# A change to a kernel

A Trainium2 kernel in Tile. Each change is traced through the code before it is run; then its result is given, and at the end why.

## The inputs

From the reference program:

~~~python
kernel_name = 'mk_xattn_ffn_d1_seqx_r4_fa3e8d'
~~~

The reference program's inputs, by name, type and shape:

~~~text
x: float32 [8, 256, 512]
fside_S2_0: float32 [256]
ctx_2048: float32 [8, 256, 512]
L0_xattn_k: float32 [32, 512]
L0_ffn_gate_w: float32 [8, 512]
L0_ffn_shared_wg: float32 [704, 512]
L0_ffn_shared_wu: float32 [704, 512]
L0_ffn_shared_wd: float32 [512, 704]
L0_ffn_exp_wg: float32 [8, 352, 512]
L0_ffn_exp_wu: float32 [8, 352, 512]
L0_ffn_exp_wd: float32 [8, 512, 352]
~~~

## The kernel

This version passes the check below.

~~~python
from contextlib import ExitStack
import concourse.bass as bass
import concourse.tile as tile
from concourse import mybir
from concourse.masks import make_identity
from concourse._compat import with_exitstack
F32 = mybir.dt.float32
I32 = mybir.dt.int32
AF = mybir.ActivationFunctionType
ALU = mybir.AluOpType
AX = mybir.AxisListType
PE = mybir.EngineType.PE
P = 128
B, D, L = 8, 256, 512
NH = 8
H = D // NH
NT = 16
R = D // NT
NTOK = NT * P
NLB = L // P
NCHUNK = 4
TPC = NT // NCHUNK
TC = TPC * P
NEXP = 8
FF = 352
F_TILES = [(0, 128), (128, 128), (256, 96)]
SFF = 2 * FF
NSF = 6
LAST = SFF % P
NGU = 2 * NLB * FF
NWD = len(F_TILES) * L
NBLK = 2 * NTOK // P + NEXP - 1
CPE = NTOK // P
NSURE = NBLK - 3
Q = 32
NQ = P // Q
HP = P // 2
SIN, SOUT = (0, 1, 0, 1), (0, 1, 1, 0)
BIN = (2, 3, 0, 1)
STRAIGHT, TURNED = (6, 7, 2, 3, 2, 5, 4), (4, 5, 3, 2)
TZ = [(d, d - 1) for d in STRAIGHT] + [(d - 1, d) for d in TURNED] + [(1, 0), (0, 1)]
NTZ = len(TZ) * HP
TZ_AT = {(0, 3): 0, (2, 3): 2, (0, 1): 3, (0, 2): 5, (1, 3): 7, (1, 2): 9}
TZ_10, TZ_01 = 11, 12
EPS = 1e-5
CTXBUFS, TZBUFS = 5, 3
WARM = 6
SCALE = 2.5
@with_exitstack
def tile_xattn_moe(
    ctx: ExitStack,
    tc: tile.TileContext,
    x: bass.AP,
    xv: bass.AP,
    cT: bass.AP,
    toep: bass.AP,
    skip: bass.AP,
    gwT: bass.AP,
    sgu: bass.AP,
    sd: bass.AP,
    egu: bass.AP,
    ed: bass.AP,
    out: bass.AP,
):
    nc = tc.nc
    V, G, A, T, S = nc.vector, nc.gpsimd, nc.scalar, nc.tensor, nc.sync
    ctx.enter_context(tc.manual_schedule())
    PS = bass.MemoryType.PSUM
    def pool(name, bufs=1, stack=ctx, **kw):
        return stack.enter_context(tc.tile_pool(name=name, bufs=bufs, **kw))
    shared_scope, conv_scope, ps_scope = ExitStack(), ExitStack(), ExitStack()
    const = pool("const")
    small = pool("small", 2)
    dram = pool("dram", space=bass.MemoryType.DRAM)
    rows = pool("rows", 4)
    shp = pool("shp", stack=shared_scope)
    cvp = pool("cvp", 3, stack=conv_scope, side="right")
    ps_acc = pool("ps_acc", 3, stack=ps_scope, space=PS)
    ps_tp = pool("ps_tp", 2, stack=ps_scope, space=PS)
    x1, x2, ctxT, tzs = {}, {}, {}, {}
    def load_tile(t):
        if t < NT:
            x1[t] = cvp.tile([P, L], F32, tag="x1", name=f"x1_{t}")
            S.dma_start(out=x1[t], in_=xv[t])
            ctxT[t] = cvp.tile([P, NLB + 2, B, R], F32, tag="ctx", name=f"ctxT_{t}", bufs=CTXBUFS)
            S.dma_start(out=ctxT[t], in_=cT[t])
    def load_residual(t):
        if 0 <= t < NT:
            x2[t] = shp.tile([P, L], F32, tag="x2", name=f"x2_{t}", bufs=9)
            S.dma_start(out=x2[t], in_=x[t])
    def load_toeplitz(h):
        if h < H:
            tzs[h] = cvp.tile([P, NTZ], F32, tag="tz", name=f"tz_{h}", bufs=TZBUFS)
            S.dma_start(out=tzs[h], in_=toep[h])
    load_tile(0)
    load_toeplitz(0)
    load_tile(1)
    load_toeplitz(1)
    ones = const.tile([P, P], F32, name="ones")
    G.memset(ones, 1.0)
    filler = rows.tile([P, 2 * P], F32, tag="xg", name="filler")
    G.memset(filler, 0.0)
    ident = const.tile([P, P], F32, name="ident")
    make_identity(nc, ident)
    skip_sb = const.tile([P, D], F32, name="skip_sb")
    S.dma_start(out=skip_sb, in_=skip.partition_broadcast(P))
    gw_sb = const.tile([P, NLB, 32], F32, name="gw_sb")
    G.memset(gw_sb, 0.0)
    S.dma_start(out=gw_sb[:, :, :NEXP], in_=gwT.rearrange("(k p) e -> p k e", p=P))
    load_tile(2)
    rank = const.tile([P, NEXP], F32, name="rank")
    base = const.tile([P, NEXP], F32, name="base")
    for e in range(NEXP):
        G.memset(rank[:, e : e + 1], float(NEXP - e))
        G.memset(base[:, e : e + 1], float(NTOK * e))
    upper = const.tile([P, P], F32, name="upper")
    G.memset(upper, 1.0)
    G.affine_select(
        out=upper,
        in_=upper,
        pattern=[[1, P]],
        compare_op=ALU.is_gt,
        fill=0.0,
        base=0,
        channel_multiplier=-1,
    )
    def iota(name, n, step, mult, base=0, dtype=F32):
        t = const.tile([P, n], dtype, name=name)
        G.iota(
            t,
            pattern=[[step, n]],
            base=base,
            channel_multiplier=mult,
            allow_small_or_imprecise_dtypes=True,
        )
        return t
    tokoff = iota("tokoff", NT, P, 1, base=-NTOK)
    lane = iota("lane", 1, 0, 1)
    blockno = iota("blockno", NBLK, 1, 0)
    thresh = iota("thresh", CPE, P, 0)
    quarter = const.tile([P, 1], F32, name="quarter")
    for q in range(NQ):
        G.memset(quarter[q * Q : (q + 1) * Q], float(q))
    place = const.tile([P, NEXP], F32, name="place")
    G.tensor_copy(place, base)
    xn_d = dram.tile([NTOK + P, L], F32, name="xn_d")
    xv_d = [dram.tile([P, L], F32, name=f"xv_d{t}") for t in range(NT)]
    NCOL = NEXP * CPE
    table = dram.tile([P * NCOL, 2], F32, name="table")
    zero = rows.tile([P, L], F32, tag="xg", name="zero")
    G.memset(zero, 0.0)
    S.dma_start(out=table.rearrange("(p c) f -> p (c f)", p=P), in_=zero[:, : 2 * NCOL])
    S.dma_start(out=xn_d[NTOK:, :], in_=zero)
    S.dma_start(out=out[NTOK:, :], in_=zero)
    entries = const.tile([P, NCHUNK, TPC, 2, 2], F32, name="entries")
    masks = []
    for n in range(2):
        G.tensor_copy(
            entries[:, :, :, n, 0], tokoff.rearrange("p (c i) -> p c i", c=NCHUNK)
        )
        masks.append(const.tile([P, 2 * TPC + 1, NEXP], F32, name=f"mask{n}"))
        G.memset(masks[n], 0.0)
    wsh = shp.tile([P, NLB, 2 * SFF], F32, name="wsh")
    wshd = shp.tile([P, NSF, L], F32, name="wshd")
    def load_shared():
        S.dma_start(out=wsh, in_=sgu)
        S.dma_start(
            out=wshd[:, : NSF - 1], in_=sd[: (NSF - 1) * P].rearrange("(t p) d -> p t d", p=P)
        )
        for half in range(2):
            S.dma_start(
                out=wshd[half * LAST : (half + 1) * LAST, NSF - 1], in_=sd[(NSF - 1) * P :]
            )
    def stats(mv, n, src):
        st = small.tile([P, V.BN_STATS_DIM], F32, tag="st", name=f"st{n}")
        V.bn_stats(st, src)
        V.bn_aggr(mv, st)
    eps = const.tile([P, 1], F32, name="eps")
    G.memset(eps, EPS)
    def root(n, var, scale):
        r = small.tile([P, 1], F32, tag="rstd", name=f"rstd{n}", bufs=3)
        A.activation(r, var, AF.Sqrt, scale=scale, bias=eps)
        return r
    def sums_of(src, scratch, n):
        mean = small.tile([P, 1], F32, tag="mean", name=f"mean{n}")
        var = small.tile([P, 1], F32, tag="var", name=f"var{n}")
        A.activation(scratch, src, AF.Identity, accum_out=mean)
        A.mul(mean, mean, -1.0 / L)
        A.activation(scratch, src, AF.Square, bias=mean, accum_out=var)
        return mean, root(n, var, 1.0 / L)
    def bias_of(n, mean, r):
        nb = small.tile([P, 1], F32, tag="nb", name=f"nb{n}", bufs=3)
        A.mul(nb, mean, r)
        return r, nb
    def rstd_of(mv, n):
        r = root(n, mv[:, 1:2], 1.0)
        V.reciprocal(r, r)
        nb = small.tile([P, 1], F32, tag="nb", name=f"nb{n}", bufs=3)
        V.scalar_tensor_tensor(nb, mv[:, 0:1], -1.0, r, ALU.mult, ALU.mult)
        return r, nb
    def normed(xn, src, rb):
        A.activation(xn, src, AF.Identity, scale=rb[0], bias=rb[1])
    def transposed(dst, src, n):
        pt = ps_tp.tile([P, NLB, P], F32, tag="tp", name=f"pt{n}")
        for k in range(NLB):
            T.transpose(pt[:, k, :], src[:, k * P : (k + 1) * P], ident)
        A.copy(dst, pt)
    vT, convT, xfT, xn1, xn2 = {}, {}, {}, {}, {}
    def make_vT(t):
        vT[t] = cvp.tile([P, NLB, B, R], F32, tag="vT", name=f"vT_{t}")
        transposed(vT[t].rearrange("p k b r -> p k (b r)"), xn1.pop(t), f"v_{t}")
    xq = {}
    def quarters(key, rows_d):
        xq[key] = cvp.tile([P, NQ, P], F32, tag="xq", name=f"xq_{key[0]}{key[1]}", bufs=3)
        for q in range(NQ):
            S.dma_start(
                out=xq[key][q * Q : (q + 1) * Q],
                in_=rows_d[:, q * P : (q + 1) * P].rearrange("(c b) m -> b c m", b=Q),
            )
    def squares_T(dst, key):
        V.transpose(
            dst.rearrange("p k (c b) -> p c k b", b=Q),
            xq.pop(key).rearrange("p c (k a) -> p c k a", a=Q),
        )
    ahead = {}
    def first_sums(t):
        if t >= NT:
            return
        xn1[t] = cvp.tile([P, NQ, NLB, Q], F32, tag="xn1", name=f"xn1_{t}", bufs=2)
        ahead[t] = sums_of(x1[t], xn1[t].rearrange("p s k a -> p (s k a)"), f"1_{t}")
    def first_norm(t):
        mean, r = ahead.pop(t)
        V.reciprocal(r, r)
        rb = bias_of(f"1_{t}", mean, r)
        xn = xn1.pop(t)
        normed(xn, x1.pop(t).rearrange("p (k s a) -> p s k a", s=NQ, a=Q), rb)
        A.dma_start(out=xv_d[t], in_=xn.rearrange("p s k a -> p (s k a)"))
    def square_vT(t):
        vT[t] = cvp.tile([P, NLB, B, R], F32, tag="vT", name=f"vT_{t}")
        squares_T(vT[t].rearrange("p k b r -> p k (b r)"), ("v", t))
    def second_norm(t, rb):
        xn = cvp.tile([P, L], F32, tag="xn2", name=f"xn2_{t}", bufs=2)
        normed(xn, x2[t], rb)
        A.dma_start(out=xn_d[t * P : (t + 1) * P, :], in_=xn)
        if t < NT - 1:
            return
        xn2[t] = cvp.tile([P, NLB, NQ, Q], F32, tag="xn1", name="xn2_kqa", bufs=2)
        A.copy(xn2[t], xn.rearrange("p (q k a) -> p k q a", q=NQ, a=Q))
    def xfT_of(t):
        c, i = divmod(t, TPC)
        if i == 0:
            xfT[c] = shp.tile([P, NLB, TPC, P], F32, tag="xfT", name=f"xfT_{c}", bufs=2)
        return xfT[c][:, :, i, :]
    def square_xfT(t):
        squares_T(xfT_of(t), ("f", t))
    def make_xfT(t):
        transposed(xfT_of(t), xn2.pop(t).rearrange("p k q a -> p (k q a)"), f"f_{t}")
    kvs = {}
    def head_cols(h):
        t, hh = divmod(h, 2)
        return t, slice(hh * NH, (hh + 1) * NH)
    def make_kv(h):
        if h >= H:
            return
        t, cols = head_cols(h)
        kv = cvp.tile([P, NLB, B, NH, NH], F32, tag="kv", name=f"kv_{h}")
        for mb in range(NLB):
            at = BIN.index(mb)
            G.tensor_tensor(
                kv[:, mb],
                vT[t][:, at, :, cols].unsqueeze(2).to_broadcast([P, B, NH, NH]),
                ctxT[t][:, at, :, cols].unsqueeze(3).to_broadcast([P, B, NH, NH]),
                ALU.mult,
            )
        kvs[h] = kv
    def conv_products(h):
        kv, tz = kvs.pop(h).rearrange("p k b j i -> p k (b j i)"), tzs.pop(h)
        pss = [
            ps_acc.tile([P, 2, B, NH, NH], F32, tag="acc", name=f"cv_{h}_{n}") for n in range(2)
        ]
        banks = [pss[lb // 2][:, lb % 2].rearrange("p b j i -> p (b j i)") for lb in range(NLB)]
        half = slice(0, HP), slice(HP, P)
        whole = slice(0, P)
        left = [[lb + 1] * 2 for lb in range(NLB)]
        def product(lb, mb, at, rows, cols):
            here = [n for n in range(2) if cols.start <= n * HP < cols.stop]
            first = left[lb][here[0]] == lb + 1
            for n in here:
                left[lb][n] -= 1
            T.matmul(
                banks[lb][cols],
                lhsT=tz[rows, at * HP : (at + len(here)) * HP],
                rhs=kv[rows, mb],
                start=first,
                stop=left[lb][here[0]] == 0,
            )
        def diagonal():
            for lb in range(NLB):
                product(lb, lb, TZ_01 if SIN[lb] else TZ_10, whole, half[1 - SOUT[lb]])
            for lb in range(NLB):
                product(lb, lb, TZ_10 if SIN[lb] else TZ_01, half[SIN[lb]], half[SOUT[lb]])
        if h == 0:
            order = [(0, 1), (0, 2), (0, 3), (1, 2), (1, 3), None, (2, 3)]
        else:
            order = [None, (0, 1), (0, 2), (1, 2), (0, 3), (1, 3), (2, 3)]
        for pair in order:
            if pair is None:
                diagonal()
            else:
                mb, lb = pair
                product(lb, mb, TZ_AT[pair], whole, whole)
        return pss
    def weigh(h, n, ps):
        t, cols = head_cols(h)
        if h % 2 == 0 and n == 0:
            convT[t] = cvp.tile([P, NLB, B, R], F32, tag="conv", name=f"convT_{t}")
        prod = cvp.tile([P, 2 * B, NH, NH], F32, tag="prod", name=f"prod_{h}_{n}", bufs=1)
        two = slice(2 * n, 2 * n + 2)
        V.tensor_tensor(
            prod,
            ps.rearrange("p k b j i -> p (k b) j i"),
            ctxT[t][:, 2 + 2 * n : 4 + 2 * n, :, cols]
            .rearrange("p k b i -> p (k b) i")
            .unsqueeze(2)
            .to_broadcast([P, 2 * B, NH, NH]),
            ALU.mult,
        )
        V.tensor_reduce(
            convT[t][:, two, :, cols].rearrange("p k b j -> p (k b) j"), prod, AX.X, ALU.add
        )
    skips, sums = {}, {}
    BY_HEAD = "p k b (h i) -> p (k b h) i"
    def skip_products(t):
        if t >= NT:
            return
        s = cvp.tile([P, NLB, B, R], F32, tag="skip", name=f"skip_{t}")
        G.tensor_tensor(s, vT[t], ctxT[t][:, :NLB], ALU.mult)
        flat = s.rearrange("p k b r -> p (k b) r")
        G.tensor_tensor(
            flat,
            flat,
            skip_sb[:, t * R : (t + 1) * R].unsqueeze(1).to_broadcast([P, NLB * B, R]),
            ALU.mult,
        )
        skips[t] = s
    def skip_sum(t):
        if t >= NT:
            return
        n = 2 * B * 2
        sums[t] = small.tile([P, 3 * n], F32, tag="w", name=f"w_{t}")
        V.tensor_reduce(
            sums[t][:, : 2 * n], skips[t].rearrange(BY_HEAD, i=NH), AX.X, ALU.add
        )
    def skip_turn(t):
        if t >= NT:
            return
        n = 2 * B * 2
        for half in range(2):
            A.copy(
                sums[t][half * HP : (half + 1) * HP, 2 * n :],
                sums[t][(1 - half) * HP : (2 - half) * HP, :n],
            )
    def skip_spread(t):
        if t >= NT:
            return
        G.tensor_tensor(
            skips[t].rearrange(BY_HEAD, i=NH),
            ctxT[t][:, 2:].rearrange(BY_HEAD, i=NH),
            sums.pop(t)[:, 2 * B * 2 :].unsqueeze(2).to_broadcast([P, NLB * B * 2, NH]),
            ALU.mult,
        )
    def add_skip(t):
        V.tensor_tensor(convT[t], convT[t], skips.pop(t), ALU.add)
    res = {}
    def residual_T(t):
        pt = ps_tp.tile([P, NLB, P], F32, tag="tp", name=f"ptr_{t}")
        for k in range(NLB):
            T.transpose(pt[:, k, :], convT[t][:, k].rearrange("p b r -> p (b r)"), ident)
        res[t] = pt
    def add_residual(t):
        V.tensor_tensor(x2[t], x2[t], res.pop(t).rearrange("p k l -> p (k l)"), ALU.add)
    lg, plT, picks = {}, {}, {}
    scatters = []
    def route_logits(c):
        pl = ps_tp.tile([P, TC], F32, tag="tp", name=f"pl_{c}")
        for k in range(NLB):
            T.matmul(
                pl[32 * k : 32 * (k + 1)],
                lhsT=gw_sb[:, k, :],
                rhs=xfT[c][:, k].rearrange("p i t -> p (i t)"),
                start=True,
                stop=True,
            )
        lg[c] = small.tile([P, TC], F32, tag="lg", name=f"lg_{c}")
        A.copy(lg[c], pl)
    def route_T(c):
        plT[c] = ps_tp.tile([P, TPC, P], F32, tag="tp", name=f"plT_{c}")
        for i in range(TPC):
            T.transpose(plT[c][:, i, :], lg[c][:, i * P : (i + 1) * P], ident)
    shape = [P, TPC, NEXP]
    def along(t):
        return t.unsqueeze(2).to_broadcast(shape)
    def route_scores(c):
        logit = small.tile(shape, F32, tag="logit", name=f"logit_{c}")
        V.tensor_reduce(
            logit,
            plT[c].rearrange("p i (k e) -> p i e k", k=NLB)[:, :, :NEXP, :],
            AX.X,
            ALU.add,
        )
        A.activation(plT[c][:, :, :NEXP], logit, AF.Sigmoid)
    def route_pick(c):
        def rt(name, s=shape, dtype=F32):
            return small.tile(s, dtype, tag=name, name=f"{name}_{c}")
        ps = plT.pop(c)
        def pt(n, m=NEXP):
            return ps[:, :, 32 * n : 32 * n + m]
        score, left, key = pt(0), pt(1), pt(2)
        best = rt("best", [P, TPC])
        top, sel = [], []
        for n in range(2):
            src = left if n else score
            top.append(rt(f"top{n}", [P, TPC]))
            sel.append(rt(f"sel{n}"))
            V.tensor_reduce(top[n], src, AX.X, ALU.max)
            V.tensor_tensor(key, src, along(top[n]), ALU.is_equal)
            V.tensor_tensor(key, key, rank.unsqueeze(1).to_broadcast(shape), ALU.mult)
            V.tensor_reduce(best, key, AX.X, ALU.max)
            V.tensor_tensor(sel[n], key, along(best), ALU.is_equal)
            if n == 0:
                V.scalar_tensor_tensor(left, sel[0], -2.0, score, ALU.mult, ALU.add)
        second, den = pt(3, 1)[:, :, 0], ps[:, :, 3 * 32 + 1]
        V.tensor_reduce(second, left, AX.X, ALU.max)
        V.tensor_tensor(den, top[0], second, ALU.add)
        V.tensor_scalar(den, den, 1e-20, 1.0 / SCALE, ALU.add, ALU.mult)
        V.reciprocal(den, den)
        entry = entries[:, c]
        for n in range(2):
            V.tensor_tensor(entry[:, :, n, 1], top[n], den, ALU.mult)
        mask = masks[c % 2]
        V.tensor_tensor(key, key, along(best), ALU.is_equal)
        V.tensor_tensor(mask[:, TPC : 2 * TPC], sel[0], key, ALU.add)
        picks[c] = (sel, entry, mask)
    ranks = {}
    def route_ranks(c):
        _, _, mask = picks[c]
        ps = ps_tp.tile([P, TPC + 1, NEXP], F32, tag="tp", name=f"rk_{c}")
        for n in range(TPC + 1):
            T.matmul(
                ps.rearrange("p i e -> p (i e)"),
                lhsT=ones if n else upper,
                rhs=mask[:, TPC - n : 2 * TPC + 1 - n].rearrange("p i e -> p (i e)"),
                start=(n == 0),
                stop=(n == TPC),
            )
        ranks[c] = ps
    def route_places(c):
        def rt(name, s=shape, dtype=F32):
            return small.tile(s, dtype, tag=name, name=f"{name}_{c}")
        sel, entry, _ = picks.pop(c)
        ps = ranks.pop(c)
        pos = ps[:, :TPC]
        V.tensor_tensor(pos, pos, place.unsqueeze(1).to_broadcast(shape), ALU.add)
        V.tensor_tensor(place, place, ps[:, TPC], ALU.add)
        for n in range(2):
            at, to = rt("at"), rt(f"to{n}", [P, TPC], I32)
            V.tensor_tensor(at, pos, sel[n], ALU.mult)
            with nc.allow_low_precision(reason="whole numbers below 2**14"):
                V.tensor_reduce(to, at, AX.X, ALU.add)
            for i in range(TPC):
                ins = G.indirect_dma_start(
                    out=table,
                    out_offset=bass.IndirectOffsetOnAxis(ap=to[:, i : i + 1], axis=0),
                    in_=entry[:, i, n, :],
                    in_offset=None,
                    bounds_check=P * NCOL - 1,
                    oob_is_err=True,
                )
                tc.declare_no_dep(ins.ins, group="table", reason="no two rows have one place")
                tc.add_to_no_dep_group("table", ins.ins)
                scatters.append(ins)
    hTs = {}
    owed = []
    def up_step(c, ft):
        if ft == 0:
            hTs[c] = shp.tile([P, NSF, TC], F32, tag="hT", name=f"hT_{c}")
        rhs = [xfT[c][:, k].rearrange("p i t -> p (i t)") for k in range(NLB)]
        pair = ps_acc.tile([P, 2, TC], F32, tag="acc", name=f"gu_{c}_{ft}")
        def product(n, m0, m):
            ps = pair[:, n]
            for k in range(NLB):
                T.matmul(
                    ps, lhsT=wsh[:, k, m0 : m0 + m], rhs=rhs[k], start=(k == 0), stop=(k == NLB - 1)
                )
            return ps
        if ft < NSF - 1:
            w = P
            g = product(0, ft * 2 * P, P)
            u = product(1, ft * 2 * P + P, P)
        else:
            w = LAST
            g = product(0, ft * 2 * P, 2 * w)
            u = g[w:]
        sg = shp.tile([P, TC], F32, tag="sg", name=f"sg_{c}_{ft}", bufs=2)
        A.activation(sg[:w], g[:w], AF.Sigmoid)
        def rest():
            V.tensor_tensor(sg[:w], sg[:w], g[:w], ALU.mult)
            if ft < NSF - 1:
                V.tensor_tensor(hTs[c][:, ft, :], sg, u, ALU.mult)
                return
            for half in range(2):
                V.tensor_tensor(
                    by_half(hTs[c][half * w : (half + 1) * w, ft], half),
                    by_half(sg[:w], half),
                    by_half(u, half),
                    ALU.mult,
                )
        owed.append(rest)
    def by_half(a, half):
        return a.rearrange("p (i h t) -> p i h t", h=2, t=P)[:, :, half]
    pair, both = [], []
    def down_step(c, i):
        t = c * TPC + i
        if i % 2 == 0:
            both.append(ps_acc.tile([P, 2, L], F32, tag="acc", name=f"dn_{t}"))
        ps = both[-1][:, i % 2]
        for ft in range(NSF - 1):
            T.matmul(
                ps,
                lhsT=hTs[c][:, ft, i * P : (i + 1) * P],
                rhs=wshd[:, ft, :],
                start=(ft == 0),
                stop=False,
            )
        pair.append((t, ps))
        if i % 2 == 0:
            return
        for half, (tt, pp) in enumerate(pair):
            at = slice(half * LAST, (half + 1) * LAST)
            j = tt - c * TPC
            T.matmul(
                pp,
                lhsT=hTs[c][at, NSF - 1, j * P : (j + 1) * P],
                rhs=wshd[at, NSF - 1, :],
                start=False,
                stop=True,
            )
        ready = pair[:]
        pair.clear()
        def rest():
            for tt, pp in ready:
                V.tensor_tensor(x2[tt], pp, x2[tt], ALU.add)
                S.dma_start(out=out[tt * P : (tt + 1) * P, :], in_=x2[tt])
        owed.append(rest)
    steps = []
    for c in range(NCHUNK):
        steps += [(8 * c + 10, up_step, c, ft) for ft in range(NSF)]
        steps += [(8 * c + 10, down_step, c, i) for i in range(TPC)]
    def settle():
        while owed:
            owed.pop(0)()
    def block_experts():
        def g(name, s, dtype=F32):
            return const.tile(s, dtype, name=name)
        V.tensor_tensor(place, place, base, ALU.subtract)
        full = g("full", [P, NEXP, CPE])
        V.tensor_tensor(
            full,
            place.unsqueeze(2).to_broadcast([P, NEXP, CPE]),
            thresh.unsqueeze(1).to_broadcast([P, NEXP, CPE]),
            ALU.is_gt,
        )
        nblk = g("nblk", [P, NEXP])
        V.tensor_reduce(nblk, full, AX.X, ALU.add)
        V.tensor_scalar_max(nblk, nblk, 1.0)
        ends = g("ends", [P, NEXP])
        V.tensor_copy(ends[:, 0:1], nblk[:, 0:1])
        for e in range(1, NEXP):
            V.tensor_tensor(ends[:, e : e + 1], ends[:, e - 1 : e], nblk[:, e : e + 1], ALU.add)
        gap = g("gap", [P, NEXP])
        V.tensor_scalar(gap, nblk, -1.0, float(CPE), ALU.mult, ALU.add)
        full_k = [P, NBLK, NEXP - 1]
        past = g("past", full_k)
        V.tensor_tensor(
            past,
            blockno.unsqueeze(2).to_broadcast(full_k),
            ends[:, : NEXP - 1].unsqueeze(1).to_broadcast(full_k),
            ALU.is_ge,
        )
        ek = g("ek", [P, NBLK], I32)
        with nc.allow_low_precision(reason="whole numbers below 8"):
            V.tensor_reduce(ek, past, AX.X, ALU.add)
        V.tensor_tensor(
            past, past, gap[:, : NEXP - 1].unsqueeze(1).to_broadcast(full_k), ALU.mult
        )
        col = g("col", [P, NBLK])
        V.tensor_reduce(col, past, AX.X, ALU.add)
        V.tensor_tensor(col, col, blockno, ALU.add)
        pick = g("pick", [P, NBLK])
        V.tensor_scalar(pick, col, lane, None, ALU.is_equal)
        used = g("used", [P, 1], I32)
        V.tensor_copy(used, ends[:, NEXP - 1 :])
        return ek, pick, used
    def load_table():
        tab = const.tile([P, P, 2], F32, name="tab")
        ins = S.dma_start(
            out=tab.rearrange("p b f -> p (b f)"),
            in_=table.rearrange("(p b) f -> p (b f)", b=P),
        )
        for s in scatters:
            tc.add_manual_dep(
                ins.ins,
                s.ins.name,
                mybir.DependencyInfo(mybir.DependencyClass.Sync, mybir.DependencyReason.DATA),
                reason="the table's rows come from all of them",
            )
        return tab
    def slots(tab, pick):
        def g(name, s, dtype=F32):
            return const.tile(s, dtype, name=name)
        by_quarter = g("by_quarter", [P, NQ, NQ, Q])
        V.tensor_copy(
            by_quarter,
            tab[:, :, 0]
            .rearrange("p (c b) -> p c b", b=Q)
            .unsqueeze(2)
            .to_broadcast([P, NQ, NQ, Q]),
        )
        ps = ps_tp.tile([P, 2 + NQ, NBLK], F32, tag="tp", name="slots_ps")
        for f in range(2):
            T.matmul(ps[:, f, :], lhsT=tab[:, :, f], rhs=pick, start=True, stop=True)
        for c in range(NQ):
            T.matmul(
                ps[:, 2 + c, :],
                lhsT=by_quarter[:, c].rearrange("p q b -> p (q b)"),
                rhs=pick,
                start=True,
                stop=True,
            )
        spare = g("spare", [P, NBLK])
        V.tensor_scalar(spare, ps[:, 0, :], 0.0, lane, ALU.is_equal, ALU.mult)
        row = g("row", [P, NBLK], I32)
        V.scalar_tensor_tensor(row, ps[:, 0, :], float(NTOK), spare, ALU.add, ALU.add)
        gate = g("gate", [P, NBLK])
        V.tensor_copy(gate, ps[:, 1, :])
        src = g("src", [P, NQ, NBLK], I32)
        for c in range(NQ):
            V.tensor_scalar_add(spare, ps[:, 2 + c, :], float(NTOK))
            V.tensor_scalar(src[:, c], spare, float(NQ), quarter, ALU.mult, ALU.add)
        return src, row, gate
    def first_of_all(t):
        mv = small.tile([P, V.BN_AGGR_DIM], F32, tag="mv", name=f"mvp_{t}")
        stats(mv, f"p_{t}", x1[t])
        xn1[t] = cvp.tile([P, L], F32, tag="xn1", name=f"xn1_{t}", bufs=2)
        normed(xn1[t], x1.pop(t), rstd_of(mv, f"p_{t}"))
    first_of_all(0)
    warm = ps_acc.tile([P, 2, L], F32, tag="acc", name="warm")[:, 0, : 2 * P]
    for _ in range(WARM):
        T.matmul(warm, lhsT=ones, rhs=filler, start=True, stop=True)
    make_vT(0)
    make_kv(0)
    first_of_all(1)
    skip_products(0)
    make_kv(1)
    todo = iter(steps)
    done = 0
    def step():
        nonlocal done
        _, f, *a = next(todo)
        f(*a)
        done += 1
    for h in range(H):
        t, odd = divmod(h, 2)
        load_toeplitz(h + 2)
        if not odd:
            load_tile(t + 3)
            load_residual(t - 1)
        elif t == NT - 1:
            load_residual(t)
        if h == 3:
            load_shared()
        if not odd:
            first_sums(t + 2)
        elif t + 2 < NT:
            first_norm(t + 2)
            quarters(("v", t + 2), xv_d[t + 2])
        c, r = divmod(h - 10, 8)
        if c >= 0 and r == 2:
            route_scores(c)
        settle()
        pss = conv_products(h)
        weigh(h, 0, pss[0])
        if odd and t > 0:
            add_residual(t - 1)
            mv = small.tile([P, V.BN_AGGR_DIM], F32, tag="mv", name=f"mv_{h}")
            stats(mv, f"2_{t}", x2[t - 1])
            rt = root(f"2_{t}", mv[:, 1:2], 1.0)
            V.reciprocal(rt, rt)
            nb = small.tile([P, 1], F32, tag="nb", name=f"nb2_{t}", bufs=3)
            V.tensor_scalar(nb, mv[:, 0:1], rt, -1.0, ALU.mult, ALU.mult)
            second_norm(t - 1, (rt, nb))
            quarters(("f", t - 1), xn_d[(t - 1) * P : t * P, :])
        if not odd and t > 0:
            add_skip(t - 1)
            if t + 1 < NT:
                square_vT(t + 1)
            if t > 1:
                square_xfT(t - 2)
        if c >= 0:
            if r == 2:
                route_pick(c)
            if r == 4:
                route_places(c)
        weigh(h, 1, pss[1])
        if odd or h == 0:
            skip_sum(t + odd)
            skip_turn(t + odd)
        if h == 0:
            make_vT(1)
        if not odd:
            skip_spread(t)
        make_kv(h + 2)
        if not odd:
            skip_products(t + 1)
        while done < min((h - 9) * 5 // 4, len(steps)) and steps[done][0] <= h:
            settle()
            step()
        if not odd and t > 0:
            residual_T(t - 1)
        if c >= 0:
            if r == 0:
                route_logits(c)
            if r == 1:
                route_T(c)
            if r == 3:
                route_ranks(c)
    last_t, last_c = NT - 1, NCHUNK - 1
    settle()
    add_skip(last_t)
    square_xfT(last_t - 1)
    step()
    residual_T(last_t)
    settle()
    add_residual(last_t)
    mv = small.tile([P, V.BN_AGGR_DIM], F32, tag="mv", name="mv_last")
    stats(mv, "2_last", x2[last_t])
    second_norm(last_t, rstd_of(mv, "_last"))
    step()
    make_xfT(last_t)
    conv_scope.close()
    wgu_pool = pool("wgu", side="right", reuse_waits="tile")
    wgu_sb = wgu_pool.tile([P, NEXP, NGU], F32, name="wgu_sb")
    for e in range(NEXP):
        S.dma_start(out=wgu_sb[:, e], in_=egu[e])
    step()
    assert done == len(steps) - NSF - TPC
    route_logits(last_c)
    settle()
    step()
    route_T(last_c)
    route_scores(last_c)
    route_pick(last_c)
    settle()
    step()
    route_ranks(last_c)
    route_places(last_c)
    ek, pick, used = block_experts()
    tab = load_table()
    settle()
    for _ in range(3):
        step()
        settle()
    src, row, gate = slots(tab, pick)
    step()
    settle()
    xn_q = xn_d.rearrange("t (q l) -> (t q) l", q=NQ)
    xgs, xTs, eks = {}, {}, {}
    def gather(k):
        if k >= NBLK:
            return
        xgs[k] = rows.tile([P, NQ, P], F32, tag="xg", name=f"xg_{k}")
        for c in range(NQ):
            G.indirect_dma_start(
                out=xgs[k][:, c, :],
                out_offset=None,
                in_=xn_q,
                in_offset=bass.IndirectOffsetOnAxis(ap=src[:, c, k : k + 1], axis=0),
                bounds_check=(NTOK + P) * NQ - 1,
                oob_is_err=True,
            )
    def load_ek(k):
        if k < NBLK:
            eks[k] = nc.values_load(
                ek[0:1, k : k + 1], engines=[PE], min_val=0, max_val=min(k, NEXP - 1),
                skip_runtime_bounds_check_because="a block's expert is a count of at most seven",
            )
    def block_T(k):
        if k >= NBLK:
            return
        xTs[k] = rows.tile([P, NLB, NQ, Q], F32, tag="xT", name=f"xT_{k}", bufs=3)
        V.transpose(
            xTs[k].rearrange("p k c b -> p c k b"),
            xgs.pop(k).rearrange("p c (k a) -> p c k a", a=Q),
        )
    AHEAD = 2
    for k in range(AHEAD + 2):
        gather(k)
    for k in range(AHEAD):
        load_ek(k)
    for k in range(TPC):
        step()
        settle()
        if k <= AHEAD:
            block_T(k)
    ps_scope.close()
    shared_scope.close()
    wd_pool = pool("wd", reuse_waits="tile")
    wd_sb = wd_pool.tile([P, NEXP, NWD], F32, name="wd_sb")
    for e in range(NEXP):
        wde = wd_sb[:, e].rearrange("p (t d) -> p t d", d=L)
        S.dma_start(
            out=wde[:, 0:2, :], in_=ed[e, 0 : 2 * P].rearrange("(t p) d -> p t d", p=P)
        )
        S.dma_start(out=wde[: FF - 2 * P, 2, :], in_=ed[e, 2 * P : FF])
    blk = pool("blk", 3, reuse_waits="tile")
    ps_b = pool("ps_b", 2, space=PS, reuse_waits="tile")
    NF = len(F_TILES)
    hs, hTb = {}, {}
    def block_up(k, last):
        n = min(k + 1, NEXP)
        ps = ps_b.tile([P, 2, L], F32, tag="up", name=f"up_{k}")
        wk = wgu_sb[:, :n].rearrange("p e f -> p (e f)")
        for m in range(2):
            for j in range(NLB):
                T.matmul(
                    ps[:, m, :FF],
                    lhsT=xTs[k][:, j].rearrange("p c b -> p (c b)"),
                    rhs=wk[:, bass.ds(eks[k] * NGU + (m * NLB + j) * FF, FF)],
                    start=(j == 0),
                    stop=(j == NLB - 1),
                )
        hk = blk.tile([P, FF], F32, tag="h", name=f"h_{k}")
        A.activation(hk, ps[:, 0, :FF], AF.Sigmoid)
        V.tensor_tensor(hk, hk, ps[:, 0, :FF], ALU.mult)
        xTs.pop(k)
        if not last:
            V.tensor_tensor(hk, hk, ps[:, 1, :FF], ALU.mult)
            hs[k] = hk
            return
        hp = blk.tile([P, NF, NQ, Q], F32, tag="hp", name=f"hp_{k}", bufs=1)
        for q0, q1, n in ((0, NQ - 1, NF), (NQ - 1, NQ, NF - 1)):
            squares = slice(q0 * NF * Q, (q0 * NF + (q1 - q0) * n) * Q)
            V.tensor_tensor(
                hp[:, :n, q0:q1].rearrange("p t q a -> p q t a"),
                hk[:, squares].rearrange("p (q t a) -> p q t a", t=n, a=Q),
                ps[:, 1, squares].rearrange("p (q t a) -> p q t a", t=n, a=Q),
                ALU.mult,
            )
        hs[k] = hp
    def last_hT(k):
        hp = hs.pop(k).rearrange("p t q a -> p (t q a)")
        pt = ps_b.tile([P, NF, P], F32, tag="dn", name=f"hT_ps_{k}")
        hT = blk.tile([P, NF, NQ, Q], F32, tag="hT", name=f"hTb_{k}")
        for ft, (f0, fw) in enumerate(F_TILES):
            T.transpose(pt[:fw, ft], hp[:, f0 : f0 + fw], ident)
        A.copy(hT[:, : NF - 1].rearrange("p t c b -> p t (c b)"), pt[:, : NF - 1])
        V.tensor_copy(hT[:fw, NF - 1].rearrange("p c b -> p (c b)"), pt[:fw, NF - 1])
        hTb[k] = hT
    def block_hT(k):
        hk = hs.pop(k)
        hT = blk.tile([P, NF, NQ, Q], F32, tag="hT", name=f"hTb_{k}")
        for c in range(NQ):
            for q in range(NQ):
                n = min(NF, FF // Q - q * NF)
                V.transpose(
                    hT[q * Q : (q + 1) * Q, :n, c],
                    hk[c * Q : (c + 1) * Q, q * NF * Q : (q * NF + n) * Q].rearrange(
                        "p (t a) -> p t a", a=Q
                    ),
                )
        hTb[k] = hT
    def block_down(k):
        n = min(k + 1, NEXP)
        ps = ps_b.tile([P, L], F32, tag="dn", name=f"y_{k}")
        wk = wd_sb[:, :n].rearrange("p e f -> p (e f)")
        hT = hTb.pop(k)
        for ft, (_, fw) in enumerate(F_TILES):
            T.matmul(
                ps,
                lhsT=hT[:fw, ft].rearrange("p c b -> p (c b)"),
                rhs=wk[:fw, bass.ds(eks[k] * NWD + ft * L, L)],
                start=(ft == 0),
                stop=(ft == NF - 1),
            )
        y = blk.tile([P, L], F32, tag="y", name=f"ys_{k}", bufs=3)
        A.activation(y, ps, AF.Copy, scale=gate[:, k : k + 1])
        G.indirect_dma_start(
            out=out,
            out_offset=bass.IndirectOffsetOnAxis(ap=row[:, k : k + 1], axis=0),
            in_=y,
            in_offset=None,
            bounds_check=NTOK + P - 1,
            oob_is_err=True,
            compute_op=ALU.add,
        )
    def blocks(first, end):
        for k in range(first, end):
            if k + AHEAD < end:
                load_ek(k + AHEAD)
                if k > first:
                    block_T(k + AHEAD)
            if k + AHEAD + 2 < end:
                gather(k + AHEAD + 2)
            if k < end - 1:
                block_up(k, False)
                block_hT(k)
                if k - 2 >= first:
                    block_down(k - 2)
            else:
                block_down(k - 2)
                block_up(k, True)
                block_down(k - 1)
                last_hT(k)
                block_down(k)
    more = nc.values_load(
        used[0:1, 0:1], min_val=NEXP, max_val=NBLK,
        skip_runtime_bounds_check_because="the rows fill at most so many blocks",
    )
    blocks(0, NSURE)
    with tc.If(more > NSURE):
        for k in range(NSURE, NBLK):
            gather(k)
        for k in range(NSURE, NBLK):
            block_T(k)
            if k < NSURE + AHEAD:
                load_ek(k)
        blocks(NSURE, NBLK)
def _orders():
    import numpy as np
    l = np.arange(L).reshape(NLB, 2, HP)
    ins = [l[mb, ::-1] if SIN[mb] else l[mb] for mb in BIN]
    outs = [l[lb, ::-1] if SOUT[lb] else l[lb] for lb in range(NLB)]
    return [np.concatenate(o).reshape(L) for o in (ins, outs)]
def _laid_out(a):
    import numpy as np
    def by_quarter(w):
        return w.reshape(NQ, NLB, Q, -1).transpose(1, 0, 2, 3).reshape(L, -1)
    _, outs = _orders()
    a = {n: v[..., outs] if v.shape[-1] == L and n != "L0_xattn_k" else v for n, v in a.items()}
    a["L0_ffn_shared_wd"], a["L0_ffn_exp_wd"] = (
        a["L0_ffn_shared_wd"][outs],
        a["L0_ffn_exp_wd"][:, outs],
    )
    ins = np.argsort(outs)[_orders()[0]]
    lag = np.arange(HP)[None, :] - np.arange(HP)[:, None]
    padded = np.concatenate([np.zeros((H, P), np.float32), a["L0_xattn_k"]], axis=1)
    toep = np.concatenate(
        [
            np.concatenate([padded[:, P + d * HP + lag] for d in above_below], axis=1)
            for above_below in TZ
        ],
        axis=2,
    )
    x = a["x"].reshape(B, NT, R, L).transpose(1, 0, 2, 3).reshape(NT, P, L)
    c = a["ctx_2048"].reshape(B, NT, R, L)
    c = np.concatenate([c[..., ins], c[..., 2 * P :]], axis=-1).reshape(B, NT, R, NLB + 2, P)
    g, u = a["L0_ffn_shared_wg"].T, a["L0_ffn_shared_wu"].T
    cols = [w[:, f : f + P] for f in range(0, SFF, P) for w in (g, u)]
    sgu = np.concatenate(cols, axis=1)
    sgu = by_quarter(sgu).reshape(NLB, P, 2 * SFF).transpose(1, 0, 2)
    gu = np.stack([a["L0_ffn_exp_wg"], a["L0_ffn_exp_wu"]], axis=1)
    gu = gu.reshape(NEXP, 2, FF, NQ, NLB, Q).transpose(0, 3, 5, 1, 4, 2)
    nf = len(F_TILES)
    squares = [q * nf + t for t in range(nf) for q in range(NQ) if q * nf + t < FF // Q]
    order = [s * Q + a for s in squares for a in range(Q)]
    return {
        "x": x,
        "xv": x[..., ins],
        "cT": c.transpose(1, 4, 3, 0, 2),
        "toep": toep,
        "skip": a["fside_S2_0"],
        "gwT": by_quarter(a["L0_ffn_gate_w"].T),
        "sgu": sgu,
        "sd": a["L0_ffn_shared_wd"].T,
        "egu": gu.reshape(NEXP, P, NGU),
        "ed": a["L0_ffn_exp_wd"].transpose(0, 2, 1)[:, order],
    }
def kernel(**inputs):
    import numpy as _np
    import concourse.bacc as _bacc
    from concourse.bass_utils import run_bass_kernel_spmd as _run
    given = _laid_out({n: _np.asarray(v) for n, v in inputs.items()})
    nc = _bacc.Bacc("TRN2", target_bir_lowering=False, num_devices=1)
    arrays, args = {}, []
    for name, a in given.items():
        a = _np.ascontiguousarray(a)
        arrays[f"in_{name}_dram"] = a
        args.append(
            nc.dram_tensor(
                f"in_{name}_dram", a.shape, mybir.dt.from_np(a.dtype), kind="ExternalInput"
            ).ap()
        )
    args.append(nc.dram_tensor("out_0_dram", (NTOK + P, L), F32, kind="ExternalOutput").ap())
    with tile.TileContext(nc) as tc:
        tile_xattn_moe(tc, *args)
    r = _run(nc, [arrays], core_ids=[0])
    o = r.results[0]["out_0_dram"][:NTOK, _np.argsort(_orders()[1])].reshape(NT, B, R, L)
    return _np.ascontiguousarray(o.transpose(1, 0, 2, 3)).reshape(B, D, L)
~~~

## The check

Each version is built for the chip and then run in the instruction-level simulator with its race detector on. The run must end, and the outputs must be finite and agree with the reference within bounds. A version can fail by a data race, a semaphore race, a deadlock, NaN or inf, wrong values, a read of memory that it has not written, or a refusal by the build. The simulator fills memory that was never written with NaN and refuses most reads of bytes that still belong to an earlier tile. Tile gives a tile its slot at its first write; tiles of one tag take their slots in the order in which the code first writes them, while other ready work may be reordered; a deadlock over slots is found when the kernel is built.

## Change 1, to the kernel above

~~~diff
--- before.py
+++ after.py
@@ -35,13 +35,14 @@
 Q = 32
 NQ = P // Q
 HP = P // 2
-SIN, SOUT = (0, 1, 0, 1), (0, 1, 1, 0)
-BIN = (2, 3, 0, 1)
-STRAIGHT, TURNED = (6, 7, 2, 3, 2, 5, 4), (4, 5, 3, 2)
+SIN, SOUT = (0, 0, 1, 1), (0, 1, 1, 0)
+BIN, BOUT = (1, 3, 0, 2), (0, 2, 1, 3)
+STRAIGHT, TURNED = (6, 7, 4, 5, 3, 2, 5, 4), (2, 3)
 TZ = [(d, d - 1) for d in STRAIGHT] + [(d - 1, d) for d in TURNED] + [(1, 0), (0, 1)]
 NTZ = len(TZ) * HP
-TZ_AT = {(0, 3): 0, (2, 3): 2, (0, 1): 3, (0, 2): 5, (1, 3): 7, (1, 2): 9}
-TZ_10, TZ_01 = 11, 12
+TZ_AT = {(0, 3): 0, (1, 3): 2, (0, 1): 4, (1, 2): 4, (0, 2): 6, (2, 3): 8}
+TZ_10, TZ_01 = 10, 11
+H9 = 10
 EPS = 1e-5
 CTXBUFS, TZBUFS = 5, 3
 WARM = 6
@@ -255,7 +256,7 @@
         squares_T(xfT_of(t), ("f", t))
     def make_xfT(t):
         transposed(xfT_of(t), xn2.pop(t).rearrange("p k q a -> p (k q a)"), f"f_{t}")
-    kvs = {}
+    kvs, kss, boths = {}, {}, {}
     def head_cols(h):
         t, hh = divmod(h, 2)
         return t, slice(hh * NH, (hh + 1) * NH)
@@ -273,47 +274,80 @@
                 ALU.mult,
             )
         kvs[h] = kv
+        if h >= H9:
+            ks = rows.tile([P, L], F32, tag="xg", name=f"ks_{h}")
+            flat = kv.rearrange("p k b j i -> p k (b j i)")
+            G.tensor_tensor(ks, flat[:, 0], flat[:, 1], ALU.add)
+            td = cvp.tile([P, 2, P], F32, tag="td", name=f"td_{h}", bufs=2)
+            tb = tzs[h][:, : 4 * P].rearrange("p (n m q) -> p n m q", n=2, m=2)
+            G.tensor_tensor(td, tb[:, :, 0], tb[:, :, 1], ALU.subtract)
+            kss[h] = ks, td
     def conv_products(h):
         kv, tz = kvs.pop(h).rearrange("p k b j i -> p k (b j i)"), tzs.pop(h)
         pss = [
             ps_acc.tile([P, 2, B, NH, NH], F32, tag="acc", name=f"cv_{h}_{n}") for n in range(2)
         ]
-        banks = [pss[lb // 2][:, lb % 2].rearrange("p b j i -> p (b j i)") for lb in range(NLB)]
+        places = [BOUT.index(lb) for lb in range(NLB)]
+        banks = [pss[n // 2][:, n % 2].rearrange("p b j i -> p (b j i)") for n in places]
         half = slice(0, HP), slice(HP, P)
         whole = slice(0, P)
-        left = [[lb + 1] * 2 for lb in range(NLB)]
-        def product(lb, mb, at, rows, cols):
+        total = [1, 2, 2, 3] if h >= H9 else [1, 2, 3, 4]
+        left = [[n] * 2 for n in total]
+        def product(lb, w, x, cols=whole):
             here = [n for n in range(2) if cols.start <= n * HP < cols.stop]
-            first = left[lb][here[0]] == lb + 1
+            first = left[lb][here[0]] == total[lb]
             for n in here:
                 left[lb][n] -= 1
             T.matmul(
                 banks[lb][cols],
-                lhsT=tz[rows, at * HP : (at + len(here)) * HP],
-                rhs=kv[rows, mb],
+                lhsT=w,
+                rhs=x,
                 start=first,
                 stop=left[lb][here[0]] == 0,
             )
+        def of(at, n=2, rows=whole):
+            return tz[rows, at * HP : (at + n) * HP]
         def diagonal():
             for lb in range(NLB):
-                product(lb, lb, TZ_01 if SIN[lb] else TZ_10, whole, half[1 - SOUT[lb]])
+                product(lb, of(TZ_01 if SIN[lb] else TZ_10, 1), kv[:, lb], half[1 - SOUT[lb]])
             for lb in range(NLB):
-                product(lb, lb, TZ_10 if SIN[lb] else TZ_01, half[SIN[lb]], half[SOUT[lb]])
+                rows = half[SIN[lb]]
+                at = TZ_10 if SIN[lb] else TZ_01
+                product(lb, of(at, 1, rows), kv[rows, lb], half[SOUT[lb]])
         if h == 0:
             order = [(0, 1), (0, 2), (0, 3), (1, 2), (1, 3), None, (2, 3)]
+        elif h < H9:
+            order = [None, (0, 2), (1, 2), (0, 1), (0, 3), (1, 3), (2, 3)]
         else:
-            order = [None, (0, 1), (0, 2), (1, 2), (0, 3), (1, 3), (2, 3)]
+            order = [None, (0, 1), (2, 3)]
         for pair in order:
             if pair is None:
                 diagonal()
             else:
                 mb, lb = pair
-                product(lb, mb, TZ_AT[pair], whole, whole)
+                product(lb, of(TZ_AT[pair]), kv[:, mb])
+        if h >= H9:
+            ks, td = kss.pop(h)
+            same = ps_acc.tile([P, 2, L], F32, tag="acc", name=f"same_{h}")[:, 0]
+            T.matmul(same, lhsT=of(TZ_AT[0, 2]), rhs=ks, start=True, stop=True)
+            again, turned = [
+                rows.tile([P, L], F32, tag="xg", name=f"{name}_{h}") for name in ("same", "turned")
+            ]
+            A.copy(again, same)
+            for n in range(2):
+                A.copy(turned[half[n]], same[half[1 - n]])
+            boths[h] = {2: again, 3: turned}
+            product(2, td[:, 1], kv[:, 1])
+            product(3, td[:, 0], kv[:, 0])
         return pss
     def weigh(h, n, ps):
         t, cols = head_cols(h)
         if h % 2 == 0 and n == 0:
             convT[t] = cvp.tile([P, NLB, B, R], F32, tag="conv", name=f"convT_{t}")
+        for i, lb in enumerate(BOUT[2 * n : 2 * n + 2]):
+            if lb in boths.get(h, ()):
+                bank = ps[:, i].rearrange("p b j i -> p (b j i)")
+                V.tensor_tensor(bank, bank, boths[h].pop(lb), ALU.add)
         prod = cvp.tile([P, 2 * B, NH, NH], F32, tag="prod", name=f"prod_{h}_{n}", bufs=1)
         two = slice(2 * n, 2 * n + 2)
         V.tensor_tensor(
@@ -552,10 +586,14 @@
                 V.tensor_tensor(x2[tt], pp, x2[tt], ALU.add)
                 S.dma_start(out=out[tt * P : (tt + 1) * P, :], in_=x2[tt])
         owed.append(rest)
+    def down_steps(c, i, n):
+        for j in range(i, i + n):
+            down_step(c, j)
     steps = []
     for c in range(NCHUNK):
         steps += [(8 * c + 10, up_step, c, ft) for ft in range(NSF)]
-        steps += [(8 * c + 10, down_step, c, i) for i in range(TPC)]
+        n = 2 if c < NCHUNK - 2 else 1
+        steps += [(8 * c + 10, down_steps, c, i, n) for i in range(0, TPC, n)]
     def settle():
         while owed:
             owed.pop(0)()
@@ -722,7 +760,7 @@
         make_kv(h + 2)
         if not odd:
             skip_products(t + 1)
-        while done < min((h - 9) * 5 // 4, len(steps)) and steps[done][0] <= h:
+        while done < h - 9 + h // (H - 1) and steps[done][0] <= h:
             settle()
             step()
         if not odd and t > 0:
@@ -939,7 +977,7 @@
     import numpy as np
     l = np.arange(L).reshape(NLB, 2, HP)
     ins = [l[mb, ::-1] if SIN[mb] else l[mb] for mb in BIN]
-    outs = [l[lb, ::-1] if SOUT[lb] else l[lb] for lb in range(NLB)]
+    outs = [l[lb, ::-1] if SOUT[lb] else l[lb] for lb in BOUT]
     return [np.concatenate(o).reshape(L) for o in (ins, outs)]
 def _laid_out(a):
     import numpy as np
~~~

### Trace

1. The hunks in order.
- Constants: new `SIN`, `BIN`, `BOUT`, 12 Toeplitz column blocks (`NTZ` 832 to 768), new `TZ_AT`, `H9 = 10`.
- `make_kv`: for h >= 10, adds `ks` (tag xg in `rows`, 4 slots) and `td` (new tag, 2 slots).
- `conv_products`: banks placed by `BOUT`, new totals, a third `acc` tile `same`, and SBUF copies `again` and `turned` (tag xg).
- `weigh`: adds those copies into PSUM.
- Steps: `down_steps` groups two tiles for chunks 0 and 1, with a new pace.
- `_orders`: `outs` follows `BOUT`.

2. Do the Toeplitz blocks match the new orders? Input slot s and output slot n need d = 2(lb-mb) + (n^SOUT) - (s^SIN). The blocks are 0:(6,5), 1:(7,6), 2:(4,3), 3:(5,4), 4:(3,2), 5:(2,1), 6:(5,4), 7:(4,3), 8:(1,2), 9:(2,3), 10:(1,0), 11:(0,1).
- (0,3): (6,5),(7,6), at 0.
- (1,3): (4,3),(5,4), at 2.
- (0,1) and (1,2), both SIN 0 and SOUT 1: (3,2),(2,1), at 4.
- (0,2): (5,4),(4,3), at 6.
- (2,3), SIN 1 and SOUT 0: (1,2),(2,3), at 8.

All agree. On the diagonal, output half 1 needs (1,0) for SIN 0 and (0,1) for SIN 1. Output half 0 needs d=0 on rows `half[SIN]`, which is the top of block 11 or the bottom of block 10. Both are what the code picks.

3. Does the context layout follow? `weigh` with n=0 reads ctx blocks 2,3 = BIN[2:] = (0,2), which must be BOUT[:2] = (0,2) with SIN = SOUT: 0=0 and 1=1. With n=1 it reads the outs-ordered tail (1,3) = BOUT[2:]. `skip_turn` swaps halves of ins positions 0,1 = (1,3), where SIN (0,1) and SOUT (1,0) differ as needed. Banks: BOUT.index gives 0,2,1,3, so `pss[0]` holds lb 0,2 and `pss[1]` holds 1,3, the convT order. `_laid_out` derives ins through argsort(outs), and the output is un-permuted with the same `_orders()[1]`.

4. Is the factored sum exact algebra? For lb 2, T02·k0 + T12·k1 = T02(k0+k1) + (T12-T02)k1. `tb` splits blocks 0..7 as [T03,T13],[T12,T02], so td[0] = T03-T13 and td[1] = T12-T02. `product(2, td[:, 1], kv[:, 1])` fits. For lb 3, T13(k0+k1) + (T03-T13)k0 uses td[0] with kv 0. T13 has columns (4,3),(5,4), which is T02 with output halves swapped, and `turned[half[n]]` reads `same[half[1 - n]]`. The identity holds, and fp32 differences add only rounding.

5. Are start and stop flags right? For h >= 10 the totals are [1,2,2,3]: lb0 diagonal; lb1 diagonal and (0,1); lb2 diagonal and td; lb3 diagonal, (2,3), td. Each half is decremented once by the diagonal, each starting its own two quadrants. Per the Trainium skill's PSUM page, `first_mm` clears only the bank × quadrants written, so the second half's start leaves the first intact. For h=0 and 1..9 the counts are 1,2,3,4 and all products occur. At h=0 the whole product starts lb1..3 and the diagonal accumulates later.

6. Can three `acc` slots deadlock? Iteration h writes conv0, conv1, same, then a step's tile. `settle()` before `conv_products` retires the previous step's readers, so `same` finds that slot. An odd down step split across iterations would hold a fourth tile. Chunks 0 and 1 use n=2, so none is split. Chunks 2 and 3 have single steps. The step list is 8+8+10+10 = 36. At h=26 index 16 runs, at h=30 index 20. At h=31 done < 23, so indices 21 and 22 run; 22 is down i=0 of chunk 2, after the last convolution. No convolution follows an open pair. The tail adds three steps: 26 = 36-6-4, as the assert wants.

7. Do step timings suit their data? Chunk 0 starts at h=10, after square_xfT(3) that iteration; chunk 1 at h=18; chunk 2 at h=26. hT has one slot; downs finish at h=17 and h=25, before the next up at 18 and 26. x2 has nine slots: x2[9] at h=20 takes x2[0], stored when `settle` ran at h=17. x2[13] at h=28 takes a chunk 1 slot; all of that chunk is settled by h=26.

8. Can tag xg run out? At iteration 10, ks_10 and ks_11 exist, and same_10 and turned_10 fill the other two slots. ks_12 is written afterwards, when the matmul of ks_10 is already queued. same_11 and turned_11 follow weigh(10), which reads the former pair. Four suffice through h=31. Older occupants filler and zero have their readers earlier in the text. td_12 follows the product with td_10, so two slots hold. `tzs[h+2]` is loaded at the top of the iteration whose `make_kv(h+2)` reads it.

9. Are operands legal? `ks` and `td` run on GpSimd with SBUF only. `same` is read by ScalarE, whole from partition 0 and as 64 partitions from 0 or 64. The new add has one PSUM input and one SBUF input and writes fp32; the PSUM page limits VectorE to one tensor input from PSUM. Every copy is written before `weigh`. `rows` is local only inside `diagonal` and `of`, so the pool name survives. The name same_h occurs twice, but `at_{c}` is already repeated by the passing code within one pool.

10. SBUF bytes, padded to 32. const 10816; small 6656; rows 14336; shp 18432+22528+12288+16384+12288+4096 = 86016. cvp: x1 6144, ctx 15360, tz 9216, vT 6144, xq 6144, xn1 4096, xn2 4096, kv 24576, conv 6144, prod 4096, skip 6144, td 2048 = 94208. Total 212032 against about 208 KiB in the Trainium skill's SBUF size table; about 800 bytes remain. The later wgu pool, 90112, is below cvp. PSUM stays 6+2 banks.

11. The forecast is a pass. The riskiest access is `same` as a third `acc` tile; `settle()` before `conv_products` and n=2 for the early chunks close it. The remaining doubt is the thin SBUF margin.

Verdict before the run: it passes the check (chance of passing: 87 in 100).

### Result

The version passed the check.

## Why change 1 passed

A near version deadlocked:

~~~text
DeadlockException: Deadlock detected!
Tile same_16_1423 (needed by I-1424, InstMatmult from kernel.py::332) is waiting for a slot of tag 'acc' of pool 'ps_acc' (bufs=3); all of that tag's slots are held by cv_16_0_1411, cv_16_1_1412, dn_0_1389.
Tile tz_19_1470 (needed by I-1471, InstDMACopy from kernel.py::95) is waiting for a slot of tag 'tz' of pool 'cvp' (bufs=3); all of that tag's slots are held by tz_16_1203, tz_17_1314, tz_18_1395.
If the tiles on a line above must be live at the same time, raise bufs= for their tag or give some of them another tag.
  line 1038, in kernel: with tile.TileContext(nc) as tc:
~~~

From that version to this one:

~~~diff
--- before.py
+++ after.py
@@ -292,5 +292,5 @@
         half = slice(0, HP), slice(HP, P)
         whole = slice(0, P)
-        total = [1, 2, 3, 3 if h >= H9 else 4]
+        total = [1, 2, 2, 3] if h >= H9 else [1, 2, 3, 4]
         left = [[n] * 2 for n in total]
         def product(lb, w, x, cols=whole):
@@ -587,8 +587,12 @@
                 S.dma_start(out=out[tt * P : (tt + 1) * P, :], in_=x2[tt])
         owed.append(rest)
+    def down_steps(c, i, n):
+        for j in range(i, i + n):
+            down_step(c, j)
     steps = []
     for c in range(NCHUNK):
         steps += [(8 * c + 10, up_step, c, ft) for ft in range(NSF)]
-        steps += [(8 * c + 10, down_step, c, i) for i in range(TPC)]
+        n = 2 if c < NCHUNK - 2 else 1
+        steps += [(8 * c + 10, down_steps, c, i, n) for i in range(0, TPC, n)]
     def settle():
         while owed:
@@ -757,5 +761,5 @@
         if not odd:
             skip_products(t + 1)
-        while done < min((h - 9) * 5 // 4, len(steps)) and steps[done][0] <= h:
+        while done < h - 9 + h // (H - 1) and steps[done][0] <= h:
             settle()
             step()
~~~

The tightest place is tag `acc`, `bufs=3`. From `H9 = 10` on, each convolution needs three slots at once: two `cv` tiles, held until `weigh`, and `same`. A down tile left open is read only by the `rest` that its odd partner appends, so `settle()` cannot free it.

In the near version the pace `(h - 9) * 5 // 4` gives 7 at h=15: six up steps and `down_step(0, 0)`. `dn_0` therefore stays open into h=16, and the message lists exactly `cv_16_0`, `cv_16_1` and `dn_0` against `same_16`. The `tz_19` line follows: `tz_16` is held by the blocked convolution.

Here `down_steps` with `n = 2` issues both halves of a pair together for chunks 0 and 1. The pace `h - 9 + h // (H - 1)` reaches index 22, the first single down step of chunk 2, only at h=31, after the last convolution. Under the old pace that index would run at h=28 and stay open (not run), so the `down_steps` and pace hunks both matter. The `total` hunk takes no slot and has no part in the deadlock: it only corrects the count for lb 2, which has two products, so that its last one gets `stop`.

The kernel before the change could leave a down tile open because it had no `same`: two `cv` tiles and one `dn` fill three slots. The deciding rule, that a tile holds its slot until its last access, here one written behind `same_16` in the order that `tc.manual_schedule()` fixes, is shown by the message and the code.

The trace in hindsight. The forecast was right. Step 6 decided it: it counted the fourth `acc` tile, saw that no pair stays open over a later convolution, and placed index 22 at h=31. Recounts agree: 8+8+10+10 = 36 steps, 23+3 = 26 at the assert, SBUF 212032 of about 212,800 bytes with about 800 left, and the Toeplitz blocks and totals of steps 2 and 5. The run settles the doubt about the SBUF margin in step 11, as far as the build goes, and the repeated name in step 9. It says nothing of the chip.

To carry over. When a change adds a live PSUM tile to a tag shared with interleaved work, count the slots at each iteration where a producer's reader is deferred to a later step, and run the pacing formula by hand to see which pairs stay open.
